# Moving the V projection of groups 2 and 7 to a later point and a different PSUM bank

A Trainium2 kernel in raw Bass, reviewed for correctness before it was run.

## The reference

~~~python
import numpy as np
import jax
import jax.numpy as jnp
def _softmax(x, axis=-1):
    return jax.nn.softmax(x, axis=axis)
def _gelu(x):
    return jax.nn.gelu(x, approximate=True)
def _silu(x):
    return jax.nn.silu(x)
def _sigmoid(x):
    return jax.nn.sigmoid(x)
def _layernorm(x, axis=-1, eps=1e-05):
    m = jnp.mean(x, axis=axis, keepdims=True)
    v = jnp.var(x, axis=axis, keepdims=True)
    return (x - m) / jnp.sqrt(v + eps)
def _scatter_add(tgt, idx, src, axis=0):
    return tgt.at[idx].add(src)
def _segment_sum(src, seg, n):
    return jax.ops.segment_sum(src, seg, n)
kernel_name = 'mk_vit_tower_cls_d1_tok_img768_r4_d9675c'
def setup_inputs(seed: int=0):
    np.random.seed(seed)
    _w = jnp.asarray
    def _rec_inputs():
        import jax
        import jax.numpy as jnp
        _rk = jax.random.key(seed)
        x = -0.00016672 + 0.999947 * jax.random.normal(jax.random.fold_in(_rk, 1), (128, 3, 64, 64), jnp.float32)
        cls_tok = 0.02 * jax.random.normal(jax.random.fold_in(_rk, 5), (1, 1, 192), jnp.float32)
        return (x, cls_tok)
    x, cls_tok = _rec_inputs()
    def _L0_tok_setup():
        import jax, jax.numpy as jnp
        import numpy as np
        BATCH = 64
        IN_CHANS = 3
        EMBED_DIM = 192
        IMG = 96
        OLD_PS = 32
        NEW_PS = 16
        def _compute_pinv(old_ps: int, new_ps: int) -> jnp.ndarray:
            old_hw = old_ps * old_ps
            basis = jnp.eye(old_hw, dtype=jnp.float32).reshape(old_hw, old_ps, old_ps)
            resize = lambda b: jax.image.resize(b, (new_ps, new_ps), method='cubic', antialias=True)
            resize_matrix = jax.vmap(resize)(basis).reshape(old_hw, new_ps * new_ps)
            return jnp.linalg.pinv(resize_matrix)
        key = jax.random.key(seed)
        k_x, k_w, k_b = jax.random.split(key, 3)
        x = jax.random.normal(k_x, (BATCH, IN_CHANS, IMG, IMG), dtype=jnp.float32)
        proj_weight = 0.02 * jax.random.normal(k_w, (EMBED_DIM, IN_CHANS, OLD_PS, OLD_PS), dtype=jnp.float32)
        proj_bias = 0.02 * jax.random.normal(k_b, (EMBED_DIM,), dtype=jnp.float32)
        pinv = _compute_pinv(OLD_PS, NEW_PS)
        return {'x': x, 'patch_size': NEW_PS, 'proj_weight': proj_weight, 'proj_bias': proj_bias, 'pinv': pinv}
    _L0_tok_all = _L0_tok_setup()
    _L0_tok_in = {k: v for k, v in _L0_tok_all.items() if k in ('proj_weight', 'proj_bias', 'pinv')}
    del _L0_tok_all
    def _L0_attn_setup():
        import jax, jax.numpy as jnp
        import numpy as np
        D_MODEL = 192
        N_HEADS = 12
        D_K = D_MODEL // N_HEADS
        key = jax.random.key(seed)
        k_x, k_wqkv, k_bqkv, k_wo, k_bo = jax.random.split(key, 5)
        s = 1.0 / np.sqrt(D_MODEL)
        return {'x': jax.random.normal(k_x, (2, 1024, D_MODEL), dtype=jnp.float32), 'w_qkv': jax.random.uniform(k_wqkv, (D_MODEL, 3 * D_MODEL), jnp.float32, -s, s), 'b_qkv': jax.random.uniform(k_bqkv, (3 * D_MODEL,), jnp.float32, -s, s), 'w_out': jax.random.uniform(k_wo, (D_MODEL, D_MODEL), jnp.float32, -s, s), 'b_out': jax.random.uniform(k_bo, (D_MODEL,), jnp.float32, -s, s)}
    _L0_attn_all = _L0_attn_setup()
    _L0_attn_in = {k: v for k, v in _L0_attn_all.items() if k in ('w_qkv', 'b_qkv', 'w_out', 'b_out')}
    del _L0_attn_all
    def _L0_ffn_setup():
        import jax, jax.numpy as jnp
        import numpy as np
        B, S, D_IN, D_HID, D_OUT = (32, 128, 192, 768, 192)
        key = jax.random.key(seed)
        k1, k2, k3, k4 = jax.random.split(key, 4)
        init_k = float(np.sqrt(1.0 / D_IN))
        init_k2 = float(np.sqrt(1.0 / D_HID))
        x = jax.random.normal(k1, (B, S, D_IN), dtype=jnp.float32)
        in_weight = jax.random.uniform(k2, (D_HID, D_IN), dtype=jnp.float32, minval=-init_k, maxval=init_k)
        in_bias = jax.random.uniform(k3, (D_HID,), dtype=jnp.float32, minval=-init_k, maxval=init_k)
        out_weight = jax.random.uniform(k4, (D_HID, D_OUT), dtype=jnp.float32, minval=-init_k2, maxval=init_k2)
        return {'x': x, 'in_weight': in_weight, 'in_bias': in_bias, 'out_weight': out_weight}
    _L0_ffn_all = _L0_ffn_setup()
    _L0_ffn_in = {k: v for k, v in _L0_ffn_all.items() if k in ('in_weight', 'in_bias', 'out_weight')}
    del _L0_ffn_all
    return {'x': x, 'cls_tok': cls_tok, 'L0_tok_proj_weight': _L0_tok_in['proj_weight'], 'L0_tok_proj_bias': _L0_tok_in['proj_bias'], 'L0_tok_pinv': _L0_tok_in['pinv'], 'L0_attn_w_qkv': _L0_attn_in['w_qkv'], 'L0_attn_b_qkv': _L0_attn_in['b_qkv'], 'L0_attn_w_out': _L0_attn_in['w_out'], 'L0_attn_b_out': _L0_attn_in['b_out'], 'L0_ffn_in_weight': _L0_ffn_in['in_weight'], 'L0_ffn_in_bias': _L0_ffn_in['in_bias'], 'L0_ffn_out_weight': _L0_ffn_in['out_weight']}
def reference(x, cls_tok, L0_tok_proj_weight, L0_tok_proj_bias, L0_tok_pinv, L0_attn_w_qkv, L0_attn_b_qkv, L0_attn_w_out, L0_attn_b_out, L0_ffn_in_weight, L0_ffn_in_bias, L0_ffn_out_weight):
    import jax
    import jax.numpy as jnp
    def _L0_tok_ref(x, patch_size, proj_weight, proj_bias, pinv):
        import jax, jax.numpy as jnp
        import numpy as np
        BATCH = 64
        IN_CHANS = 3
        EMBED_DIM = 192
        IMG = 96
        OLD_PS = 32
        NEW_PS = 16
        def _compute_pinv(old_ps: int, new_ps: int) -> jnp.ndarray:
            old_hw = old_ps * old_ps
            basis = jnp.eye(old_hw, dtype=jnp.float32).reshape(old_hw, old_ps, old_ps)
            resize = lambda b: jax.image.resize(b, (new_ps, new_ps), method='cubic', antialias=True)
            resize_matrix = jax.vmap(resize)(basis).reshape(old_hw, new_ps * new_ps)
            return jnp.linalg.pinv(resize_matrix)
        ps = int(patch_size)
        E, C, oh, ow = proj_weight.shape
        w = jnp.einsum('po,eco->ecp', pinv, proj_weight.reshape(E, C, oh * ow))
        w = w.reshape(E, C, ps, ps)
        B, _, H, W = x.shape
        gh, gw = (H // ps, W // ps)
        xp = x.reshape(B, C, gh, ps, gw, ps)
        out = jnp.einsum('bcipjq,ecpq->bije', xp, w) + proj_bias
        return out.reshape(B, gh * gw, E)
    def _L0_attn_ref(x, w_qkv, b_qkv, w_out, b_out):
        import jax, jax.numpy as jnp
        import numpy as np
        D_MODEL = 192
        N_HEADS = 12
        D_K = D_MODEL // N_HEADS
        B, S, E = x.shape
        qkv = x @ w_qkv + b_qkv
        qkv = qkv.reshape(B, S, 3, N_HEADS, D_K)
        qkv = jnp.transpose(qkv, (2, 0, 3, 1, 4))
        q, k, v = (qkv[0], qkv[1], qkv[2])
        scores = jnp.einsum('bhsd,bhtd->bhst', q, k) / jnp.sqrt(jnp.float32(D_K))
        attn = jax.nn.softmax(scores, axis=-1)
        ctx = jnp.einsum('bhst,bhtd->bhsd', attn, v)
        ctx = jnp.transpose(ctx, (0, 2, 1, 3)).reshape(B, S, E)
        return ctx @ w_out + b_out
    def _L0_ffn_ref(x, in_weight, in_bias, out_weight):
        import jax, jax.numpy as jnp
        import numpy as np
        B, S, D_IN, D_HID, D_OUT = (32, 128, 192, 768, 192)
        lead = x.shape[:-1]
        xt = x.reshape(-1, in_weight.shape[1])
        h = jax.nn.gelu(jnp.einsum('td,hd->th', xt, in_weight) + in_bias, approximate=False)
        out = jnp.einsum('th,ho->to', h, out_weight)
        return out.reshape(*lead, out_weight.shape[1])
    h = _L0_tok_ref(x, 16, L0_tok_proj_weight, L0_tok_proj_bias, L0_tok_pinv)
    h = jnp.concatenate([jnp.broadcast_to(cls_tok, (h.shape[0], 1, h.shape[2])), h], axis=1)
    h = h + _L0_attn_ref(_layernorm(h, axis=-1), L0_attn_w_qkv, L0_attn_b_qkv, L0_attn_w_out, L0_attn_b_out)
    h = h + _L0_ffn_ref(_layernorm(h, axis=-1), L0_ffn_in_weight, L0_ffn_in_bias, L0_ffn_out_weight)
    return h
_drawn_inputs = setup_inputs
def setup_inputs(seed=0):
    import zlib
    import numpy as np
    out = dict(_drawn_inputs(seed))
    spreads = {}
    factors = {'cls_tok': 2.965,
     'L0_tok_proj_bias': 3.901,
     'L0_attn_b_qkv': 2.921,
     'L0_ffn_in_bias': 5.034}
    for name, (base, spread) in spreads.items():
        noise = np.random.default_rng([zlib.crc32(name.encode()), seed]).standard_normal(out[name].shape)
        drawn = base * np.exp(spread * noise) if base else spread * noise
        out[name] = jnp.asarray(drawn.astype(out[name].dtype))
    for name, factor in factors.items():
        out[name] = (out[name] * factor).astype(out[name].dtype)
    return out
~~~

## The kernel before

This version passed the check below.

Parts that the change does not touch are left out, as marked.

~~~python
from contextlib import ExitStack
import concourse.bass as bass
from concourse import mybir
F32 = mybir.dt.float32
F32R = mybir.dt.float32r
ALU = mybir.AluOpType
ACT = mybir.ActivationFunctionType
AX = mybir.AxisListType
P = 128
E = 192
EH = E // 2
HEADS, DK = 12, 16
HH = HEADS // 2
B, C, PIX = 128, 3, 256
OLD = 1024
NP, NT = 16, 17
GB = 16
G = B // GB
GT = GB * NP
TILES = GT // P
CW = 2 * GB
QT = GB * NT
QW = QT + 32 - NT
SB = 8
STEPS = GB // SB
HK = HH * NT
HID = 768
HC = HID // P
XSLOTS = 3
XC = C * PIX // P
OC = OLD // P
EPS = 1e-5
SCALE = DK ** -0.5
WARM = 2
def vit_tower(nc, xt, wt, pinvt, pbias, cls, wqkv, bqkv, bv, wout, bout, win, bin_, w2, ident, hmask, v_dram, vcls_dram,
              out_p, out_c):
    with ExitStack() as ctx:
        def sb(name, shape, dt=F32):
            return ctx.enter_context(nc.sbuf_tensor(name, shape, dt))
        def pb(name):
            return ctx.enter_context(nc.psum_tensor(name, [P, 512], F32))
        def sem(name):
            return ctx.enter_context(nc.semaphore(name))
# ... lines 44 to 55 left out
        pbias_s = sb("pbias_s", [P, E])
        bout_s = sb("bout_s", [P, E])
        bv_s = sb("bv_s", [P, E])
        id_s = sb("id_s", [P, P])
        id_r = sb("id_r", [P, P], F32R)
        mask_s = sb("mask_s", [EH, HH])
        mhalf = sb("mhalf", [P, TILES + 1])
        x_s = sb("x_s", [P, XSLOTS, XC, GT])
        h_s = sb("h_s", [P, 2, TILES, E])
        hcls = sb("hcls", [P, E])
        hb_s = sb("hb_s", [P, 4, TILES, E])
        hbcls = sb("hbcls", [P, E])
        st = sb("st", [P, 2, TILES + 1, 6])
        mv = sb("mv", [P, 2, TILES + 1, 2])
        ve = sb("ve", [P, 2, TILES + 1])
        rstd = sb("rstd", [P, 2, TILES + 1])
        xn1 = sb("xn1", [P, TILES, E])
        xn2 = sb("xn2", [P, TILES + 1, E])
        xs1 = sb("xs1", [P, TILES, 2, E], F32R)
        xs2 = sb("xs2", [P, TILES + 1, 2, E], F32R)
        xT1 = sb("xT1", [P, 3, GT + CW], F32R)
        xT2 = sb("xT2", [P, 3, GT + P], F32R)
        qT = sb("qT", [EH, 2, 2, QW])
        kT = sb("kT", [EH, 2, QT])
        vcls = sb("vcls", [CW, E])
        kbd = sb("kbd", [EH, 2, GB, HK])
        vbd = sb("vbd", [HK, 2, GB, 2, EH])
        ssub = sb("ssub", [P, 2, HEADS * NT])
        pexp = sb("pexp", [P, 2, HEADS * NT])
        smax = sb("smax", [P, 2 * HEADS])
        ssum = sb("ssum", [P, 2 * HEADS])
        rinv = sb("rinv", [P, 2 * HEADS])
        pT = sb("pT", [HK, 2, 2, 2, P])
        cT = sb("cT", [EH, 2, 2, GT])
        cTc = sb("cTc", [EH, 2, B])
        h2 = sb("h2", [P, 2, TILES, E])
        h2c = sb("h2c", [P, E])
        win_raw = wt_s[:, 0:4, :].rearrange("p a b -> p (a b)").rearrange("p (c h) -> p c h", c=3)
        spare = wt_s[:, 4:8, :].rearrange("p a b -> p (a b)")
        v_tok = spare[:, 0:2 * E].rearrange("p (t e) -> p t e", t=TILES)
        cx = spare[:, 2 * E:4 * E].rearrange("p (t e) -> p t e", t=2)
        os_ = spare[:, 4 * E:8 * E].rearrange("p (r t e) -> p r t e", r=2, t=TILES)
        gl_raw = pinv_s[:].rearrange("p a b -> p (a b)").rearrange("p (r n) -> p r n", n=512)
        w2_raw = wqkv_raw[:].rearrange("p a b -> p (a b)")[:, 0:HC * E].rearrange("p (c e) -> p c e", c=HC)
        gl = [sb("gl_hi", [P, HC, GT + P], F32R), sb("gl_lo", [P, HC, GT + P], F32R)]
        osc = sb("osc", [P, E])
        d_ps = [pb("d0"), pb("d1"), pb("d2"), pb("d3")]
        s_ps, a_ps = pb("s_ps"), pb("a_ps")
        v_ps = [pb("v0"), pb("v1")]
        rest_ps = [a_ps, d_ps[2], d_ps[3]]
        fold_ps = [s_ps, a_ps, v_ps[0], v_ps[1]]
        def qkv_bank(p, f):
            if f == 2:
                return (d_ps[1], d_ps[0], v_ps[0])[min(p, 2)]
            return d_ps[2 + f]
        def half_bank(p, f, m):
            bank = (s_ps, a_ps)[f] if p == 0 and m == 1 else qkv_bank(p, f)
            return bank[:, 0:GT + CW] if p == 0 else bank[:, m * GT:(m + 1) * GT]
        def attn_bank(s):
            return v_ps[0] if s == 1 else a_ps
        def turn_bank(p, t):
            return v_ps[t] if p >= 3 else d_ps[t + (2 if p == 2 else 0)]
        def embed_bank(a, t):
            return v_ps[t] if a == 2 else d_ps[t + (2 if a == 1 else 0)]
        def ffn_bank(g, f):
            return d_ps[(3, 2 if g == G - 2 else 0, 1)[f]]
        w_in = [sem(f"w_in{k}") for k in range(OC)]
        x_in = [sem(f"x_in{r}") for r in range(XSLOTS)]
        cls_in, small_in, wqkv_in, late_in, win_in = map(sem, ("cls_in", "small_in", "wqkv_in", "late_in", "win_in"))
        v_in = [sem("v_in0"), sem("v_in1")]
        v_stored, vcls_stored, vcls_in = map(sem, ("v_stored", "vcls_stored", "vcls_in"))
        out_done = [sem("out_done0"), sem("out_done1"), sem("out_done2")]
        pe_fold, pe_embed, pe_t1, pe_qk, pe_v, pe_s, pe_pt, pe_pv, pe_ct, pe_o, pe_t2, pe_f1, pe_f2 = map(sem, (
            "pe_fold", "pe_embed", "pe_t1", "pe_qk", "pe_v", "pe_s", "pe_pt", "pe_pv", "pe_ct", "pe_o", "pe_t2",
            "pe_f1", "pe_f2"))
        pe_cls_t = sem("pe_cls_t")
        act_x1, act_qk, act_exp, act_pt, act_ct, act_x2, act_g, act_hi1, act_hi2, act_w, act_gh = map(sem, (
            "act_x1", "act_qk", "act_exp", "act_pt", "act_ct", "act_x2", "act_g", "act_hi1", "act_hi2", "act_w", "act_gh"))
        act_cls_x, act_cls_hi = map(sem, ("act_cls_x", "act_cls_hi"))
        dve_fold, dve_h, dve_xn, dve_lo, dve_k, dve_val, dve_sub, dve_cx, dve_h2, dve_xn2, dve_lo2, dve_out = map(sem, (
            "dve_fold", "dve_h", "dve_xn", "dve_lo", "dve_k", "dve_val", "dve_sub", "dve_cx", "dve_h2", "dve_xn2",
            "dve_lo2", "dve_out"))
        dve_ve, dve_chain, dve_cls_xn, dve_cls_lo, dve_cls_val, dve_init, dve_w, dve_gl = map(sem, (
            "dve_ve", "dve_chain", "dve_cls_xn", "dve_cls_lo", "dve_cls_val", "dve_init", "dve_w", "dve_gl"))
        pool_rstd, pool_hb, pool_zero, pool_w = map(sem, ("pool_rstd", "pool_hb", "pool_zero", "pool_w"))
        ITER = range(-2, G + 1)
        order = [("cls", 0)]
        for i in ITER:
            if i >= 1:
                order.append(("ln2", i - 1))
            if i == G - 1:
                order.append(("early", 0))
            if i + 2 < G:
                order.append(("ln1", i + 2))
        nth = {what: n + 1 for n, what in enumerate(order)}
        block = ctx.enter_context(nc.Block())
        @block.sync
        def _(sp):
            def load_x(g):
                if g >= XSLOTS:
                    sp.wait_ge(pe_embed, TILES * (g - XSLOTS + 1))
                sp.dma_start(x_s[:, g % XSLOTS], xt[g]).then_inc(x_in[g % XSLOTS], 16)
            for k in range(OC):
                sp.dma_start(wt_s[:, k], wt[:, k]).then_inc(w_in[k], 16)
                if k % 2 == 0:
                    sp.dma_start(pinv_s[:, k:k + 2], pinvt[:, k:k + 2]).then_inc(w_in[k], 16)
            load_x(0)
            load_x(1)
            load_x(2)
# ... lines 165 to 207 left out
        def _(pe):
            def mm(out, lhsT, rhs, start, stop):
                return pe.matmul(out, lhsT, rhs, start=start, stop=stop)
            def split_product(out, hi, lo, cols, xT, n):
                mm(out, hi[:, 0, cols], xT[:, 0, 0:n], True, False)
                mm(out, lo[:, 0, cols], xT[:, 0, 0:n], False, False)
                mm(out, lo[0:E - P, 1, cols], xT[0:E - P, 1, 0:n], False, False)
                mm(out, hi[:, 1, cols], xT[:, 1, 0:n], False, False)
                return mm(out, hi[:, 2, cols], xT[:, 2, 0:n], False, True)
            def fold(k):
                pe.wait_ge(w_in[k], 32 if k % 2 == 0 else 16)
                for ph in range(2):
                    for n in range(2):
# ... lines 221 to 231 left out
            def turn(bank, xs, t):
                src = xs[:, t].rearrange("p a e -> p (a e)")
                for c in range(3):
                    last = pe.transpose(bank[:, c * P:(c + 1) * P].bitcast(F32R), src[:, c * P:(c + 1) * P], id_r[:, :])
                return last
            def project_v(bank, t, at):
                cols, tok = slice(2 * E, 3 * E), slice(t * P, (t + 1) * P if t < TILES else GT + CW)
                out = bank[0:tok.stop - tok.start, at:at + E]
                x0, x1, x2 = (xT1[:, c, tok] for c in range(3))
# ... lines 241 to 243 left out
                mm(out, x1, wqkv_hi[:, 1, cols], False, False)
                return mm(out, x2, wqkv_hi[:, 2, cols], False, True)
            def project(g, f):
                n = GT + (CW if g == 0 else 0)
                for m in range(2):
                    last = split_product(half_bank(g, f, m)[0:EH, :], wqkv_hi, wqkv_lo,
                                         slice(f * E + m * EH, f * E + (m + 1) * EH), xT1, n)
                return last
            def scores(s):
                g = s // STEPS
# ... lines 254 to 289 left out
                for tl in range(2):
                    for hf in range(2):
                        last = pe.transpose(attn_bank(s)[0:EH, (hf * 2 + tl) * P:(hf * 2 + tl + 1) * P],
                                            cx[:, tl, hf * EH:(hf + 1) * EH], id_s[:, :])
                last.then_inc(pe_ct, 1)
            def out_proj(bank, lhs, t):
                for kc in range(2):
                    last = mm(bank[:, 0:E], lhs[:, kc, t * P:(t + 1) * P], wout_s[:, kc, :], kc == 0, kc == 1)
                last.then_inc(pe_o, 1)
            def ffn1(bank, f):
                for m in range(2):
                    last = split_product(bank[:, m * GT:(m + 1) * GT], win_hi, win_lo,
                                         slice((2 * f + m) * P, (2 * f + m + 1) * P), xT2, GT)
                last.then_inc(pe_f1, 1)
            def high_product(bank, c, t):
                return mm(bank[:, 0:2 * E], gl[0][:, c, t * P:(t + 1) * P], w2_s[:, c].rearrange("p r e -> p (r e)"),
                          c == 0, c == HC - 1)
            def low_product(bank, c, t):
                return mm(bank[:, 0:E], gl[1][:, c, t * P:(t + 1) * P], w2_s[:, c, 0], False, False)
            def ffn2(bank, t, parts):
                for split, chunks in parts:
                    pe.wait_ge(act_gh, split)
                    for c in chunks:
                        if c < HC - 1:
                            high_product(bank, c, t)
                for split, chunks in parts:
                    pe.wait_ge(dve_gl, split)
                    for c in chunks:
                        low_product(bank, c, t)
                high_product(bank, HC - 1, t).then_inc(pe_f2, 1)
            pe.wait_ge(dve_init, 1)
            for n in range(WARM):
                mm(d_ps[3][0:EH, :], cT[:, 0, 0, 0:EH], cT[:, 0].rearrange("p h t -> p (h t)"), True, True)
            for k in range(4):
                fold(k)
            pe.wait_ge(dve_cls_lo, 1)
            turn(d_ps[0], xs1, 0).then_inc(pe_cls_t, 1)
            fold(4)
            fold(5)
            pe.wait_ge(act_cls_x, 1)
            pe.wait_ge(dve_w, 1)
            project_v(d_ps[2], TILES, 0).then_inc(pe_v, 1)
            fold(6)
            fold(7)
            pe.wait_ge(dve_fold, 4)
            def project_group(p, f):
                pe.wait_ge(act_x1, p + 1)
                if f < 2 and p == 0:
                    pe.wait_ge(dve_h, 2 * TILES)
                if f < 2 and p == 1:
                    pe.wait_ge(act_qk, 2 - f)
                if f < 2 and p >= 3:
                    pe.wait_ge(dve_out, TILES * (p - 2))
                if f < 2:
                    project(p, f).then_inc(pe_qk, 1)
                else:
                    for t in range(TILES):
                        last = project_v(qkv_bank(p, f), t, t * E)
                    last.then_inc(pe_v, 1)
            def embed_group(a, t):
                if a == 3:
                    pe.wait_ge(dve_val, 2)
                elif a >= 3:
                    pe.wait_ge(dve_h2, TILES * (a - 3) + t + 1)
                if a == 0:
                    pe.wait_ge(dve_cls_val, 1)
                embed(a, t, embed_bank(a, t))
            def turn_group(p):
                pe.wait_ge(dve_lo, p + 1)
                if p == 0:
                    pe.wait_ge(dve_h, TILES)
                if p == 1:
                    pe.wait_ge(dve_val, 1)
                if p == 2:
                    pe.wait_ge(act_qk, 2 * p)
                if p >= 3:
                    pe.wait_ge(act_x2, p - 2)
                turn(turn_bank(p, 0), xs1, 0)
                turn(turn_bank(p, 1), xs1, 1).then_inc(pe_t1, 1)
            def second_ffn(e, t):
                if e == 0 and t == 0:
                    pe.wait_ge(pool_w, 2)
                ffn2(d_ps[2 + t], t, [(3 * e + f + 1, (2 * f, 2 * f + 1)) for f in range(3)])
            for a in range(2):
                for t in range(TILES):
                    embed_group(a, t)
            embed_group(2, 0)
            turn_group(0)
            embed_group(2, 1)
            for f in (1, 2, 0):
                project_group(0, f)
            for i in range(G):
                prj, emb, fin = i + 1 < G, i + 2 < G, i >= 1
                p, a, d = i + 1, i + 2, i - 1
                s0, s1 = STEPS * i, STEPS * i + 1
                if i == 0:
                    turn_group(p)
                    project_group(p, 1)
                if i == 1:
                    embed_group(a, 1)
                scores(s0)
                if i == 0:
                    project_group(p, 2)
                    project_group(p, 0)
                    p_transposes(s0)
                    scores(s1)
                    embed_group(a + 1, 0)
                    pv(s0)
                    p_transposes(s1)
                    c_transposes(s0)
                    pv(s1)
                    continue
                if i == 1:
                    c_transposes(s0 - 1)
                if prj:
                    turn_group(p)
                if i >= 2:
                    second_ffn(i - 2, 0)
                if 2 <= i < G - 1:
                    second_ffn(i - 2, 1)
                if d == 0:
                    pe.wait_ge(late_in, 16 * 3)
                pe.wait_ge(act_ct, STEPS * (d + 1))
                pe.wait_ge(act_g, 3 * d)
                if i == 1:
                    pe.wait_ge(dve_h, TILES * a + 1)
                out_proj(d_ps[0], cT[:, d % 2], 0)
                if i == 1:
                    pe.wait_ge(dve_h, TILES * a + 2)
                if i < G - 1:
                    out_proj(d_ps[1], cT[:, d % 2], 1)
                p_transposes(s0)
                if i == G - 1:
                    out_proj(d_ps[1], cT[:, d % 2], 1)
                if prj:
                    project_group(p, 2)
                if emb and i >= 2:
                    embed_group(a, 0)
                elif prj:
                    project_group(p, 1)
                pv(s0)
                scores(s1)
                if emb and i >= 2:
                    embed_group(a, 1)
                elif i == G - 1:
                    second_ffn(i - 2, 1)
                if emb and i >= 2:
                    pe.wait_ge(dve_lo2, d + 1)
                    turn(v_ps[0], xs2, 0)
                    turn(v_ps[1], xs2, 1).then_inc(pe_t2, 1)
                c_transposes(s0)
                if not emb:
                    pe.wait_ge(dve_lo2, d + 1)
                    turn(v_ps[0], xs2, 0)
                    turn(v_ps[1], xs2, 1).then_inc(pe_t2, 1)
                if emb and i >= 2:
                    project_group(p, 1)
                if i == 1:
                    pe.wait_ge(dve_lo2, d + 1)
                    turn(v_ps[0], xs2, 0)
                    turn(v_ps[1], xs2, 1).then_inc(pe_t2, 1)
                if i == G - 2:
                    project_group(p, 0)
                p_transposes(s1)
                if emb:
                    project_group(p, 0)
                if i == G - 1:
                    pe.wait_ge(act_ct, s0 + 1)
                    out_proj(d_ps[0], cT[:, i % 2], 0)
                if i != G - 2:
                    pv(s1)
                pe.wait_ge(act_x2, d + 1)
                if d == 0:
                    pe.wait_ge(pool_w, 1)
                if prj:
                    pe.wait_ge(act_qk, 2 * p + 1)
                else:
                    pe.wait_ge(dve_out, TILES * d)
                ffn1(d_ps[3], 0)
                if i == G - 2:
                    pv(s1)
                if emb:
                    pe.wait_ge(dve_h, TILES * a + 1)
                if i == G - 1:
                    c_transposes(s1)
                ffn1(ffn_bank(d, 1), 1)
                if i < G - 1:
                    c_transposes(s1)
                if emb:
                    pe.wait_ge(dve_h, TILES * a + 2)
                ffn1(ffn_bank(d, 2), 2)
                if i == G - 1:
                    pe.wait_ge(dve_lo2, G)
                    turn(d_ps[0], xs2, 2).then_inc(pe_t2, 1)
            def early_ffn(bank, chunks):
                for n, c in enumerate(chunks):
                    last = split_product(bank[:, n * P:(n + 1) * P], win_hi, win_lo, slice(c * P, (c + 1) * P),
                                         xT2[:, :, GT:GT + P], P)
                last.then_inc(pe_f1, 1)
            pe.wait_ge(act_ct, STEPS * G)
            out_proj(s_ps, cT[:, (G - 1) % 2], 1)
            out_proj(a_ps, cTc, 0)
            pe.wait_ge(act_x2, G)
            early_ffn(v_ps[0], range(4))
            early_ffn(v_ps[1], range(4, HC))
            second_ffn(G - 2, 0)
            pe.wait_ge(dve_lo2, G + 1)
            turn(d_ps[0], xs2, 0)
            turn(s_ps, xs2, 1).then_inc(pe_t2, 1)
            second_ffn(G - 2, 1)
            pe.wait_ge(act_x2, G + 1)
            for f in range(3):
                if f > 0:
                    pe.wait_ge(dve_out, TILES * (G - 2) + f)
                ffn1(rest_ps[f], f)
            ffn2(d_ps[1], 2, [(3 * (G - 1) + 1, range(4)), (3 * (G - 1) + 2, range(4, HC))])
            for f in range(3):
                pe.wait_ge(act_gh, 3 * (G - 1) + 2 + f + 1)
                for c in (2 * f, 2 * f + 1):
                    for t in range(2 if c < HC - 1 else 0):
                        high_product(v_ps[t], c, t)
            pe.wait_ge(dve_gl, 3 * G + 2)
            for t in range(2):
                for c in range(HC):
                    low_product(v_ps[t], c, t)
                high_product(v_ps[t], HC - 1, t).then_inc(pe_f2, 1)
        @block.scalar
        def _(act):
# ... lines 518 to 531 left out
            def c_out(s):
                g = s // STEPS
                act.wait_ge(pe_ct, s + 1)
                if s % STEPS == 0 and g >= 2:
                    act.wait_ge(pe_o, TILES * (g - 1))
                src = attn_bank(s)[0:EH, :].rearrange("p (h b q) -> p h b q", h=2, q=32)
# ... lines 538 to 540 left out
            def with_bias(f, m, src, dst):
                return act.activation(dst, src, ACT.Identity, bias=bqkv_s[:, 2 * f + m:2 * f + m + 1])
            def images(f, r, m):
                return (qT[:, r, m, 0:QT], kT[:, m, :])[f].rearrange("p (b t) -> p b t", t=NT)
            def qk_out(g, f):
                act.wait_ge(pe_qk, 2 * g + (1 if f == 1 else 2))
                if f == 0 and g >= 2:
                    act.wait_ge(pe_s, STEPS * (g - 1))
                if f == 1 and g >= 1:
                    act.wait_ge(dve_k, g)
                for m in range(2):
# ... lines 552 to 554 left out
                    if g == 0:
                        for r in range(2 if f == 0 else 1):
                            last = with_bias(f, m, bank[:, GT:GT + GB], images(f, r, m)[:, :, NP])
                last.then_inc(act_qk, 1)
            def turn_out(bank, xT, t):
                return act.activation(xT[:, :, t * P:(t + 1) * P],
                                      bank[:, 0:3 * P].rearrange("p (c t) -> p c t", c=3), ACT.Copy)
            def high(xs, xn, n, at=0):
                return act.activation(xs[:, at:at + n, 0, :], xn[:, at:at + n, :], ACT.Copy)
            splits = [0]
            def hidden(src, chunks, cols):
# ... lines 566 to 577 left out
            def gelu(g, f):
                act.wait_ge(pe_f1, 3 * g + f + 1)
                if f == 0 and g >= 1:
                    act.wait_ge(pe_f2, TILES * g)
                hidden(ffn_bank(g, f), (2 * f, 2 * f + 1), slice(0, GT))
# ... lines 583 to 588 left out
            act.wait_ge(pe_cls_t, 1)
            act.activation(xT1[:, :, GT:GT + CW], d_ps[0][:, 0:3 * P].rearrange("p (c t) -> p c t", c=3)[:, :, 0:CW],
                           ACT.Copy).then_inc(act_cls_x, 1)
            act.wait_ge(dve_init, 2)
# ... lines 593 to 611 left out
            for i in range(G):
                prj, emb, fin = i + 1 < G, i + 2 < G, i >= 1
                p, a, d = i + 1, i + 2, i - 1
                s0, s1 = STEPS * i, STEPS * i + 1
                if i >= 1 and prj:
                    turned_1(p)
                if i == 0:
# ... lines 619 to 642 left out
                exp(s1)
                if not emb:
                    c_out(s0)
                if i == 1:
                    c_out(s0)
                act.wait_ge(pe_t2, d + 1)
                if d >= 1:
                    act.wait_ge(pe_f1, 3 * d)
                turn_out(v_ps[0], xT2, 0)
                turn_out(v_ps[1], xT2, 1).then_inc(act_x2, 1)
                if emb and i >= 2:
                    c_out(s0)
                    qk_out(p, 1)
# ... lines 656 to 673 left out
            act.wait_ge(pe_t2, G)
            turn_out(d_ps[0], xT2, 2).then_inc(act_x2, 1)
            gelu(G - 2, 2)
            act.wait_ge(dve_xn2, G + 1)
            act.wait_ge(pe_t2, G - 1)
            high(xs2, xn2, 2).then_inc(act_hi2, 1)
            for bank, part in ((v_ps[0], range(4)), (v_ps[1], range(4, HC))):
                act.wait_ge(pe_f1, 3 * (G - 1) + (1 if part[0] == 0 else 2))
                hidden(bank, part, slice(GT, GT + P))
            act.wait_ge(pe_t2, G + 1)
            act.wait_ge(pe_f1, 3 * (G - 1))
            turn_out(d_ps[0], xT2, 0)
            turn_out(s_ps, xT2, 1).then_inc(act_x2, 1)
            act.wait_ge(pe_f2, TILES * (G - 1))
# ... lines 688 to 691 left out
        def _(dve):
# ... lines 693 to 705 left out
            def normalise(src, dst, ln, n, what, at=0):
                dve.wait_ge(pool_rstd, nth[what])
                for t in range(at, at + n):
                    ins = dve.tensor_scalar(dst[:, t, :], src(t), mv[:, ln, t, 0:1], rstd[:, ln, t:t + 1],
                                            ALU.subtract, ALU.mult)
                return ins
            def low(xs, xn, n, at=0):
                return dve.tensor_tensor(xs[:, at:at + n, 1, :], xn[:, at:at + n, :],
                                         xs[:, at:at + n, 0, :].bitcast(F32), ALU.subtract)
            def softmax_top(s):
# ... lines 716 to 723 left out
            def softmax_sum(s):
# ... lines 725 to 727 left out
                linked[0] += 1
                return linked[0]
            def context(s, summed):
                dve.wait_ge(pe_pv, s + 1)
# ... lines 732 to 738 left out
            def masks(g):
# ... lines 740 to 746 left out
                ins.then_inc(dve_k, 1)
            def values(g):
                dve.wait_ge(pe_v, g + 2)
                if g >= 1:
# ... lines 751 to 768 left out
            dve.wait_ge(pe_v, 1)
            dve.tensor_tensor(vcls[:], d_ps[2][0:CW, 0:E], bv_s[0:CW, :], ALU.add).then_inc(dve_cls_val, 1)
            for n in range(4):
                dve.wait_ge(pe_fold, n + 1)
                dve.tensor_copy(wf[:, n // 2].rearrange("p c e -> p (c e)")[:, (n % 2) * 288:(n % 2 + 1) * 288],
                                fold_ps[n][:, 0:288]).then_inc(dve_fold, 1)
            def embedded(a, t):
                dve.wait_ge(pe_embed, TILES * a + t + 1)
                if a >= 2 and t == 0:
                    dve.wait_ge(pool_hb, a - 1)
                dve.tensor_tensor(h_s[:, a % 2, t, :], embed_bank(a, t)[:, 0:E], pbias_s[:],
                                  ALU.add).then_inc(dve_h, 1)
            def norm_stats_1(a):
                dve.wait_ge(dve_h, TILES * (a + 1))
                stats(lambda t: h_s[:, a % 2, t, :], 0, TILES)
            def norm_1(a):
# ... lines 785 to 802 left out
            def finished(e, t):
                if e >= 2 and t == 0:
                    dve.wait_ge(out_done[e % 2], 16 * (e // 2))
                dve.wait_ge(pe_f2, TILES * e + t + 1)
                output(os_[:, e % 2, t, :], d_ps[2 + t], h2[:, e % 2, t, :])
            for t in range(TILES):
                embedded(0, t)
            norm_stats_1(0)
            norm_1(0)
            low_1(0)
            for t in range(TILES):
                embedded(1, t)
            norm_stats_1(1)
            norm_1(1)
            embedded(2, 0)
            low_1(1)
            embedded(2, 1)
            values(0)
            masks(0)
            norm_stats_1(2)
            for i in range(G):
                prj, emb, fin = i + 1 < G, i + 2 < G, i >= 1
                p, a, d = i + 1, i + 2, i - 1
                s0, s1 = STEPS * i, STEPS * i + 1
                if i == 0:
                    softmax_top(s0)
                    values(p)
                    norm_1(a)
                    summed = softmax_sum(s0)
                    softmax_top(s1)
                    embedded(a + 1, 0)
                    context(s0, summed)
                    masks(p)
                    summed = softmax_sum(s1)
                    low_1(a)
                    context(s1, summed)
                    continue
                if i == 1:
                    embedded(a, 1)
                softmax_top(s0)
                if i == G - 1:
                    low_gelu(i - 2, 2)
                if i >= 2:
                    finished(i - 2, 0)
                if i >= 2:
                    summed = softmax_sum(s0)
                if 2 <= i < G - 1:
                    finished(i - 2, 1)
                dve.wait_ge(pool_hb, d + 1)
                for t in range(TILES):
                    dve.wait_ge(pe_o, TILES * d + t + 1)
                    dve.tensor_tensor(h2[:, d % 2, t, :], d_ps[t][:, 0:E], hb_s[:, d % 4, t, :],
                                      ALU.add).then_inc(dve_h2, 1)
                dve.wait_ge(dve_h2, TILES * (d + 1))
                stats(lambda t: h2[:, d % 2, t, :], 1, TILES)
                if i == 1:
                    summed = softmax_sum(s0)
                if prj:
                    values(p)
                if d >= 1:
                    dve.wait_ge(act_hi2, d)
                normalise(lambda t: h2[:, d % 2, t, :], xn2, 1, TILES, ("ln2", d)).then_inc(dve_xn2, 1)
                dve.wait_ge(dve_xn2, d + 1)
                if emb and i >= 2:
                    embedded(a, 0)
                context(s0, summed)
                if i == 1 or not emb:
                    softmax_top(s1)
                dve.wait_ge(act_hi2, d + 1)
                low(xs2, xn2, TILES).then_inc(dve_lo2, 1)
                if i > 1 and emb:
                    softmax_top(s1)
                if emb:
                    if i >= 2:
                        embedded(a, 1)
                    norm_stats_1(a)
                summed = softmax_sum(s1)
                if emb:
                    norm_1(a)
                if prj:
                    masks(p)
                if i == G - 1:
                    finished(i - 2, 1)
                    dve.wait_ge(pe_o, TILES * i + 1)
                    dve.wait_ge(pool_hb, i + 1)
                    link(dve.tensor_tensor(h2[:, i % 2, 0, :], d_ps[0][:, 0:E], hb_s[:, i % 4, 0, :], ALU.add))
                    stats(lambda t: h2[:, i % 2, 0, :], 1, 1, at=2)
                context(s1, summed)
                if i == G - 1:
                    normalise(lambda t: h2[:, i % 2, 0, :], xn2, 1, 1, ("early", 0), at=2).then_inc(dve_xn2, 1)
                    dve.wait_ge(dve_xn2, G)
                    dve.wait_ge(act_hi2, G)
                    low(xs2, xn2, 1, at=2).then_inc(dve_lo2, 1)
                low_gelu(d, 0)
                if emb:
                    low_1(a)
                low_gelu(d, 1)
                if i < G - 2:
                    low_gelu(d, 2)
            d = G - 1
            last_h2 = [h2[:, d % 2, 1, :], h2c[:]]
            for t in range(2):
                dve.wait_ge(pe_o, TILES * d + t + 2)
                ins = dve.tensor_tensor(last_h2[t], (s_ps, a_ps)[t][:, 0:E], (hb_s[:, d % 4, 1, :], hbcls[:])[t],
                                        ALU.add)
            link(ins)
            stats(lambda t: last_h2[t], 1, 2)
            low_gelu(G - 2, 2)
            dve.wait_ge(act_hi2, G - 1)
            normalise(lambda t: last_h2[t], xn2, 1, 2, ("ln2", d)).then_inc(dve_xn2, 1)
            dve.wait_ge(dve_xn2, G + 1)
            dve.wait_ge(act_hi2, G + 1)
            low(xs2, xn2, 2).then_inc(dve_lo2, 1)
            finished(G - 2, 0)
            low_hidden(3 * (G - 1) + 1, range(4), slice(GT, GT + P))
            low_hidden(3 * (G - 1) + 2, range(4, HC), slice(GT, GT + P))
            finished(G - 2, 1)
            dve.wait_ge(out_done[d % 2], 16 * (d // 2))
            for f in range(3):
                low_hidden(3 * (G - 1) + 2 + f + 1, (2 * f, 2 * f + 1), slice(0, GT))
            dve.wait_ge(pe_f2, TILES * d + 1)
            output(os_[:, d % 2, 0, :], d_ps[1], h2[:, d % 2, 0, :])
            for t in range(2):
                dve.wait_ge(pe_f2, TILES * d + t + 2)
                output((os_[:, d % 2, 1, :], osc[:])[t], v_ps[t], last_h2[t])
        @block.gpsimd
        def _(pool):
            def inverse_root(ln, n, what, at=0):
                pool.wait_ge(dve_ve, nth[what])
                pool.tensor_tensor(rstd[:, ln, at:at + n], ve[:, ln, at:at + n], mhalf[:, 0:n],
                                   ALU.pow).then_inc(pool_rstd, 1)
            pool.wait_ge(dve_init, 2)
            inverse_root(0, 1, ("cls", 0))
# ... lines 936 to 957 left out
def kernel(x, cls_tok, L0_tok_proj_weight, L0_tok_proj_bias, L0_tok_pinv, L0_attn_w_qkv, L0_attn_b_qkv,
# ... lines 959 to 962 left out
    def lay(a):
        return np.ascontiguousarray(a)
    def chunks(w):
        return np.concatenate([w, w], axis=0).reshape(3, P, -1).transpose(1, 0, 2)
    xp = np.asarray(x).reshape(G, GB, C, 4, 16, 4, 16).transpose(0, 2, 4, 6, 1, 3, 5)
    xp = xp.reshape(G, XC, P, GT).transpose(0, 2, 1, 3)
# ... lines 969 to 985 left out
    args = [nc.dram_tensor(n, a.shape, F32, kind="ExternalInput").ap() for n, a in arrays.items()]
    v_dram = nc.dram_tensor("v_dram", [G, GT, E], F32, kind="Internal").ap()
    vcls_dram = nc.dram_tensor("vcls_dram", [CW, E], F32, kind="Internal").ap()
    out_p = nc.dram_tensor("out_p", [G, P, TILES, E], F32, kind="ExternalOutput").ap()
    out_c = nc.dram_tensor("out_c", [B, E], F32, kind="ExternalOutput").ap()
    vit_tower(nc, *args, v_dram, vcls_dram, out_p, out_c)
    r = run_bass_kernel_spmd(nc, [arrays], core_ids=[0]).results[0]
    patches = np.asarray(r["out_p"]).transpose(0, 2, 1, 3).reshape(B, NP, E)
    return np.concatenate([np.asarray(r["out_c"]).reshape(B, 1, E), patches], axis=1)
~~~

## The change

The V projection of the early and late groups no longer shares `v_ps[0]` with the attention work and the second layer norm's turns. For groups 2 and 7 it now goes into `d_ps[0]` and is issued later on the tensor engine, with `values(p)` moved to a matching later point on the vector engine. Groups 3 to 6 keep their old place through `v_early(p)`. A new wait on `dve_h2` keeps the projection behind the evacuation of the output projection that used the bank before.

~~~diff
--- before.py
+++ after.py
@@ -105,10 +105,12 @@
         rest_ps = [a_ps, d_ps[2], d_ps[3]]
         fold_ps = [s_ps, a_ps, v_ps[0], v_ps[1]]
         def qkv_bank(p, f):
             if f == 2:
-                return (d_ps[1], d_ps[0], v_ps[0])[min(p, 2)]
+                return v_ps[0] if v_early(p) else d_ps[0 if p else 1]
             return d_ps[2 + f]
+        def v_early(p):
+            return 3 <= p < G - 1
         def half_bank(p, f, m):
             bank = (s_ps, a_ps)[f] if p == 0 and m == 1 else qkv_bank(p, f)
             return bank[:, 0:GT + CW] if p == 0 else bank[:, m * GT:(m + 1) * GT]
         def attn_bank(s):
@@ -339,8 +341,10 @@
                 if f < 2 and p == 1:
                     pe.wait_ge(act_qk, 2 - f)
                 if f < 2 and p >= 3:
                     pe.wait_ge(dve_out, TILES * (p - 2))
+                if f == 2 and p >= 2 and not v_early(p):
+                    pe.wait_ge(dve_h2, TILES * (p - 1))
                 if f < 2:
                     project(p, f).then_inc(pe_qk, 1)
                 else:
                     for t in range(TILES):
@@ -420,9 +424,9 @@
                     out_proj(d_ps[1], cT[:, d % 2], 1)
                 p_transposes(s0)
                 if i == G - 1:
                     out_proj(d_ps[1], cT[:, d % 2], 1)
-                if prj:
+                if v_early(p):
                     project_group(p, 2)
                 if emb and i >= 2:
                     embed_group(a, 0)
                 elif prj:
@@ -430,8 +434,10 @@
                 pv(s0)
                 scores(s1)
                 if emb and i >= 2:
                     embed_group(a, 1)
+                elif i == G - 2:
+                    project_group(p, 2)
                 elif i == G - 1:
                     second_ffn(i - 2, 1)
                 if emb and i >= 2:
                     pe.wait_ge(dve_lo2, d + 1)
@@ -450,8 +456,11 @@
                     turn(v_ps[1], xs2, 1).then_inc(pe_t2, 1)
                 if i == G - 2:
                     project_group(p, 0)
                 p_transposes(s1)
+                if i == 1:
+                    pe.wait_ge(dve_h, TILES * a + 1)
+                    project_group(p, 2)
                 if emb:
                     project_group(p, 0)
                 if i == G - 1:
                     pe.wait_ge(act_ct, s0 + 1)
@@ -856,9 +865,9 @@
                 dve.wait_ge(dve_h2, TILES * (d + 1))
                 stats(lambda t: h2[:, d % 2, t, :], 1, TILES)
                 if i == 1:
                     summed = softmax_sum(s0)
-                if prj:
+                if v_early(p):
                     values(p)
                 if d >= 1:
                     dve.wait_ge(act_hi2, d)
                 normalise(lambda t: h2[:, d % 2, t, :], xn2, 1, TILES, ("ln2", d)).then_inc(dve_xn2, 1)
@@ -875,11 +884,15 @@
                 if emb:
                     if i >= 2:
                         embedded(a, 1)
                     norm_stats_1(a)
+                if i == G - 2:
+                    values(p)
                 summed = softmax_sum(s1)
                 if emb:
                     norm_1(a)
+                if i == 1:
+                    values(p)
                 if prj:
                     masks(p)
                 if i == G - 1:
                     finished(i - 2, 1)
~~~

## The check

The check is the build for the chip, then a run in the instruction-level simulator with its race detector on. The run must end, and the outputs must be finite and agree with the reference within bounds. The ways it can end:

A. it passes
B. a data race: two accesses to the same memory (SBUF, PSUM or DRAM) that nothing orders, a PSUM bank conflict among them
C. a semaphore race: a wait that different increments can meet, or an increment or clear that is not ordered with a wait and can change what the wait sees
D. deadlock or hang: instructions wait on each other for ever, whether the build finds the cycle, the simulator stops, or the run times out
E. NaN or inf turns up in an output or on the way
F. wrong values: finite, but they differ from the reference by more than the check allows
G. a read of memory that was never written or still holds another tile's data, or an access out of bounds
H. the build refuses the kernel: no space, an operand or instruction that the hardware rules do not allow, or a check of the builder such as low-precision accumulation
I. the chip stops the program with an error

## The review, before the run

Constants: G = 8, TILES = 2, STEPS = 2. `v_early(p)` holds for p = 3..6. V therefore uses `d_ps[1]` for p = 0, `d_ps[0]` for p = 1, 2 and 7, and `v_ps[0]` for p = 3..6. Only trips i = 1 (p = 2) and i = 6 (p = 7) change.

**Counts.** Each group still projects V once and calls `values` once. In the loop, i = 1 uses the new `if i == 1`, i = 2..5 use `v_early`, and i = 6 uses `elif i == G - 2`. At i = 7, `v_early(8)` is false. `pe_v` reaches g + 2 for group g, as `values` expects. Safe.

**Entry into `d_ps[0]`.** The previous owner is `out_proj(d_ps[0], ...)`, read by the `h2` addition. `pe.wait_ge(dve_h2, TILES * (p - 1))` asks for 2 at i = 1 and 12 at i = 6, which are the counts after both tiles of d = 0 and d = 5. The added `dve_h` wait for 7 repeats one made before `out_proj`. Safe.

**xT1 reuse.** V still precedes `project_group(p, 0)` on PE in both trips, so the last `pe_qk` of the group still follows V. Safe.

**Deadlock.** At i = 1, `values(2)` follows `softmax_sum(3)` and `norm_1(3)`, while PE issues V after `p_transposes(3)`. At i = 6, DVE needs `scores(13)` for `softmax_top(13)`, and PE issues that before V. No cycle found in the visible code. The sync queue's order is left out, so a little doubt remains.

**Exit from `d_ps[0]`.** This deserves the least trust. After V lands there, the next PE writer in the same trip is `ffn1(ffn_bank(d, 1), 1)`. `ffn_bank` gives `d_ps[0]` for f = 1 unless g = 6; here d is 0 and 5. It writes columns 0 to 511, while V occupies columns 0 to 383. PE may write only after `values(p)` has read the bank, which means `dve_val` at 3 for group 2 and at 8 for group 7.

PE waits at i = 1 between V(2) and that write:
- `project_group(2, 0)` waits for `act_x1` ≥ 3, already met.
- `pv(3)` needs the transposed probabilities and group 1's V. Its body is left out, but neither needs `values(2)`.
- `act_x2` ≥ 1 follows the turn of `xs2`, released by `dve_lo2`. DVE now increments that before `values(2)`.
- `pool_w` ≥ 1 concerns weights.
- `act_qk` ≥ 5 is `qk_out(2, 1)`, which waits for `dve_k` ≥ 2, that is `masks(1)`.
- `dve_h` ≥ 7 was met by `embedded(3, 0)`.

None of these implies that `values(2)` has run. The first PE wait that would is the one in `c_transposes(3)`, through `context(3)`, and for i < 7 that comes after the write.

At i = 6, `dve_lo2` ≥ 6 is again incremented before `values(7)`. `act_qk` ≥ 15 needs `masks(6)` but not `values(7)`. The `if emb` wait is skipped, and `pv(13)` needs the probabilities and group 6's V. The write is unguarded here too.

The old code was safe because `values(p)` preceded `low(xs2, ...)` on DVE, so the `dve_lo2` wait before `turn(v_ps[0], xs2, 0)` covered the read. For p = 1 in `d_ps[0]`, `embed_group(3, 0)` waits explicitly for `dve_val` 2. The move loses the first protection and adds no counterpart of the second.

The Trainium skill's PSUM page says the hardware does not arbitrate a TensorE write against a VectorE access in one bank and quadrant. A semaphore must separate them.

**Values.** PE does `project(p, 0)`, `pv(s1)` and the first `ffn1` chunk in between, in varying order, so DVE would probably finish its read in time. Wrong numbers are less likely than a report of unordered accesses.

**Other points.** No shape, dtype or arithmetic changes. V fills `d_ps[0]` in columns 0 to 383 before it is read. `v_early` is defined after `qkv_bank` but before any call.

A missing `dve_val` wait before `ffn1(ffn_bank(d, 1), 1)` is the expected fault. The possible escapes are a wait in the omitted `pv` body or a detector that sees only overlap in time.

Chances: A 14%, B 78%, C 1%, D 3%, E 0.5%, F 2%, G 0.5%, H 0.5%, I 0.5%.

Forecast: B

## The result

The version failed with a data race.

~~~text
PsumBankConflict: PSUM bank conflict (core 0): PE WRITE(d0) and the earlier DVE READ(d0) both use PSUM bank 0, partitions 0-31, and nothing orders them: the earlier instruction is DVE instruction #100 and engine PE is only synchronized with DVE instructions through #90. Two engines may not access one 2048-byte PSUM bank within the same 32-partition quadrant at the same time, reads included and whether or not their bytes overlap (here partitions 0-127 on DVE and 0-127 on PE): the bank is one single-ported RAM per partition and the hardware does not arbitrate. On trn2 the NEFF runs to completion and NRT reports TRAINIUM_NC_ERROR_TYPE_PSUM_COLLISION (NRT_EXEC_COMPLETED_WITH_ERR, code 1004), a colliding read can return corrupted data and a colliding Activation or DVE write is mostly dropped; measured for every pairing of a PE write, an Activation read or write and a DVE read or write in one block, clean across quadrants and across banks. Order the two with a semaphore wait, or put them on different banks. (neuron-cc's scheduler fences such pairs, in a pass concourse does not run; Tile serializes the accesses to each PSUM bank.)
Prior Instruction I-2929 : DVE TensorTensor wait:S[v_stored]>=32 out=[dt.float32@wt_s_set+2304:[[4608, 128], [1, 384]]] in=[dt.float32@d0_set:[[512, 128], [1, 384]], dt.float32@bv_s_set:[[192, 128], [0, 2], [1, 192]]] op=AluOpType.add  update:S[dve_val]++1
Current Instruction I-696 :  PE Matmult wait:S[dve_h]>=7 out=[dt.float32@d0_set:[[512, 128], [1, 256]]] in=[dt.float32r@xT2_set:[[1152, 128], [1, 256]], dt.float32r@win_hi_set+256:[[2304, 128], [1, 128]]] start_tensor_calc=True stop_tensor_calc=False tile_size=(128, 128) tile_position=(0, 0) 
~~~

## The repair

A later version passed the same check. Against the failing version:

~~~diff
--- before.py
+++ after.py
@@ -445,46 +445,47 @@
                     turn(v_ps[1], xs2, 1).then_inc(pe_t2, 1)
                 c_transposes(s0)
                 if not emb:
                     pe.wait_ge(dve_lo2, d + 1)
                     turn(v_ps[0], xs2, 0)
                     turn(v_ps[1], xs2, 1).then_inc(pe_t2, 1)
                 if emb and i >= 2:
                     project_group(p, 1)
                 if i == 1:
+                    pe.wait_ge(dve_h, TILES * a + 1)
+                    project_group(p, 2)
                     pe.wait_ge(dve_lo2, d + 1)
                     turn(v_ps[0], xs2, 0)
                     turn(v_ps[1], xs2, 1).then_inc(pe_t2, 1)
                 if i == G - 2:
                     project_group(p, 0)
                 p_transposes(s1)
-                if i == 1:
-                    pe.wait_ge(dve_h, TILES * a + 1)
-                    project_group(p, 2)
                 if emb:
                     project_group(p, 0)
                 if i == G - 1:
                     pe.wait_ge(act_ct, s0 + 1)
                     out_proj(d_ps[0], cT[:, i % 2], 0)
                 if i != G - 2:
                     pv(s1)
                 pe.wait_ge(act_x2, d + 1)
                 if d == 0:
                     pe.wait_ge(pool_w, 1)
                 if prj:
                     pe.wait_ge(act_qk, 2 * p + 1)
                 else:
                     pe.wait_ge(dve_out, TILES * d)
                 ffn1(d_ps[3], 0)
                 if i == G - 2:
                     pv(s1)
-                if emb:
+                if v_early(p):
                     pe.wait_ge(dve_h, TILES * a + 1)
+                elif prj:
+                    pe.wait_ge(dve_val, p + 1)
                 if i == G - 1:
                     c_transposes(s1)
                 ffn1(ffn_bank(d, 1), 1)
                 if i < G - 1:
                     c_transposes(s1)
                 if emb:
                     pe.wait_ge(dve_h, TILES * a + 2)
                 ffn1(ffn_bank(d, 2), 2)
                 if i == G - 1:
~~~

## Which parts matter

Each of these was run through the same check:

- only the part of the repair at lines 454 to 454 (from `pe.wait_ge(dve_lo2, d + 1)`) of the failing version: failed with a data race ("PsumBankConflict: PSUM bank conflict (core 0): DVE READ(d0) and the earlier PE WRITE(d0) both use PSUM bank 0, partitions 0-31, and nothing orders them: the earlier instruction is PE instruction #348 and engine DVE is only synchronized with PE instructions through #328. Two engines may not access one 2048-byte PSUM bank within the same 32-partition quadrant at the same time, reads included and whether or not their bytes overlap (here partitions 0-127 on PE and 0-127 on DVE): the bank is one single-ported RAM per partition and the hardware does not arbitr")
- only the part of the repair at lines 460 to 462 (from `if i == 1:`) of the failing version: deadlocked ("DeadlockException: Deadlock detected! / simulate(): machine quiescent with 47 timeline(s) still parked — deadlock: /   core 0 I-123: parked on SemWait { wait: SyncWait { sync_type: semaphore, id: 156, ant_name: Some("dve_val"), wait_mode: sem_ge_imm, wait_value: Some(3), wait_reg: None }, receive_overhead_ns: 0 }")
- only the part of the repair at lines 480 to 482 (from `if emb:`) of the failing version: passed the check

## Why

The change gives `d_ps[0]` a new occupant in two trips and moves the read that empties it. The lines are `return v_ps[0] if v_early(p) else d_ps[0 if p else 1]`, the two new `project_group(p, 2)` calls and the two new `values(p)` calls. At i = 1 the occupant is V of group 2, and at i = 6 it is V of group 7.

The tool's write can be placed. Its operand `win_hi_set+256` is column (2f + m) × 128 with f = 1 and m = 0. Its wait `S[dve_h]>=7` is `TILES * a + 1` with a = 3, so i = 1. It is therefore the first matmul of `ffn1(ffn_bank(d, 1), 1)` with d = 0, which goes to `d_ps[0]`.

The read takes `d0`, adds `bv_s`, writes into `wt_s` (where `v_tok` lies) and increments `dve_val`, so it belongs to `values`. Only groups 1, 2 and 7 use `d_ps[0]` for V. The wait `S[v_stored]>=32` fits two earlier stores, hence group 2, but the line that makes it is left out.

In PE code order V(2) is followed by `project_group(2, 0)`, `pv(3)`, the waits on `act_x2`, `pool_w` and `act_qk`, then `ffn1` with f = 0 and f = 1. None of the visible waits requires `values(2)`. DVE now increments `dve_lo2` in `low(xs2, xn2, TILES)` before it reaches `values(2)`, so the wait on `dve_lo2` no longer implies the read. That fits DVE #100 lying beyond #90. In this run the read came first in time, but nothing forced it.

The part at lines 480 to 482 passes alone and decides the matter. `elif prj:` with `pe.wait_ge(dve_val, p + 1)` makes PE wait for 3 at i = 1 and for 8 at i = 6. The printed read covers 384 columns, both tiles, and increments once, so p + 1 means that `values(p)` has read the bank. This is a real ordering, and it cures the fault. The `dve_h` wait that this part drops at i = 1 was already made before `out_proj(d_ps[0], ...)`. For p = 3 to 6 it stays, because there `embed_group(a, 0)` fills `d_ps[0]`.

The other two parts together only move V(2) ahead of the `dve_lo2` wait, the turns and `p_transposes(s1)`. They are not needed for the check.

- The addition at line 454 alone projects V(2) twice. The first projection already raises `pe_v` to 4, which is what `values(2)` waits for, so the second write is unordered with that read. Later `pe_v` counts are also one ahead. This fits the conflict in the other direction, though the truncated message gives the PE write only by its number, #348, and not its operands.
- The deletion at lines 460 to 462 alone removes V(2). On DVE, `values(2)` at i = 1 waits for `pe_v` ≥ 4 and stands before `context(3)`. On PE, `c_transposes(3)` at i = 1 stands before `project_group(3, 2)` at i = 2, the next increment of `pe_v`. DVE waits for that increment, and PE, if the left-out body of `c_transposes` waits for the context as its use of `cx` suggests, waits for DVE. The printed instruction parked on `dve_val` ≥ 3 fits a `values(2)` that never ran; its engine is not named.

The check stopped at i = 1. Whether i = 6 would be reported on its own, and what the first two parts do together without the third, was not run.

## On a chip

It can do harm. The Trainium skill's PSUM page says that the hardware neither arbitrates nor stalls when TensorE writes a bank and quadrant that VectorE is reading: the run ends with status 1004 and the read can return wrong data, and by the code a write that landed before the read would replace V with FFN sums. It needs bad timing, since the simulated read came before the write, and no run on a chip is shown.

## The review in hindsight

The review was right. The deciding step was to name the next PE writer of `d_ps[0]` after V, `ffn1(ffn_bank(d, 1), 1)`, and then test every PE wait in between with its number: `act_x2` ≥ 1, `act_qk` ≥ 5, `dve_h` ≥ 7 and the rest. The tool's write carries exactly the wait on `dve_h` ≥ 7.

It also found why the old code was safe: `values(p)` stood before `low(xs2, ...)` on DVE, so the `dve_lo2` wait covered the read. The missing wait it named, on `dve_val` before that `ffn1`, is the part of the repair that passes alone.

Its expectation that DVE would probably read in time agrees with the tool's "earlier DVE READ(d0)". Its claim that i = 6 is unguarded too fits the visible lines (the body of `pv` is left out), but the report does not confirm it.

## What to carry to other kernels

When a product moves to another PSUM bank or its evacuation moves later, list the next writer of the new bank in the writing engine's code order and find a wait that implies the evacuation has run. A wait on a different semaphore covers the read only if the awaited increment cannot come before the read has finished, which here rested on the read standing before that increment on the reading engine; moving the read past the increment removed the cover without touching the wait. The guard at the entry of a bank says nothing about its exit: here the `dve_h2` wait held the entry, and the added `dve_val` wait closed the exit.
